# First batch group peeled out of the five engines' hardware loops, with zero-valued semaphore waits dropped by a helper

A Trainium2 kernel in raw Bass, reviewed for correctness before it was run.

## The reference

~~~python
import numpy as np
import jax
import jax.numpy as jnp
def _softmax(x, axis=-1):
    return jax.nn.softmax(x, axis=axis)
def _gelu(x):
    return jax.nn.gelu(x, approximate=True)
def _silu(x):
    return jax.nn.silu(x)
def _sigmoid(x):
    return jax.nn.sigmoid(x)
def _layernorm(x, axis=-1, eps=1e-05):
    m = jnp.mean(x, axis=axis, keepdims=True)
    v = jnp.var(x, axis=axis, keepdims=True)
    return (x - m) / jnp.sqrt(v + eps)
def _scatter_add(tgt, idx, src, axis=0):
    return tgt.at[idx].add(src)
def _segment_sum(src, seg, n):
    return jax.ops.segment_sum(src, seg, n)
kernel_name = 'mk_flamingo_gated_d1_seqx_r4_252bfd'
def setup_inputs(seed: int=0):
    np.random.seed(seed)
    _w = jnp.asarray
    def _rec_inputs():
        import jax
        import jax.numpy as jnp
        _rk = jax.random.key(seed)
        x = -0.000125 + 0.9999 * jax.random.normal(jax.random.fold_in(_rk, 1), (16, 128, 256), jnp.float32)
        _lenS = 128 - jax.random.randint(jax.random.fold_in(_rk, 7), (16,), 0, max(1, 128 // 4) + 1, jnp.int32)
        _lenS2 = 128 - jax.random.randint(jax.random.fold_in(_rk, 8), (16,), 0, max(1, 128 // 4) + 1, jnp.int32)
        _ctx_2048P = jax.random.normal(jax.random.fold_in(_rk, 11), (16, 16, 512), jnp.float32)
        _ctx_2048c = jax.random.dirichlet(jax.random.fold_in(_rk, 511), 0.3 * jnp.ones((16,), jnp.float32), (16, 128))
        _ctx_2048t = jnp.einsum('bsk,bkd->bsd', _ctx_2048c, _ctx_2048P)
        _ctx_2048t = _ctx_2048t * jax.lax.rsqrt(jnp.mean(jnp.square(_ctx_2048t)) + 1e-12) * 0.953939
        ctx_2048 = -1.39393e-06 + 0.999914 * (_ctx_2048t + 0.3 * jax.random.normal(jax.random.fold_in(_rk, 611), (16, 128, 512), jnp.float32))
        _g = jax.random.normal(jax.random.fold_in(_rk, 9001), (2, 1), jnp.float32)
        _g = jnp.sign(_g) * jnp.maximum(jnp.abs(_g), 1.0) + (_g == 0) * 1.0
        g_xattn = _g[0]
        g_ffn = _g[1]
        return (x, ctx_2048, g_xattn, g_ffn)
    x, ctx_2048, g_xattn, g_ffn = _rec_inputs()
    def _L0_xattn_setup():
        import jax, jax.numpy as jnp
        import numpy as np
        B, N, DIM = (8, 1024, 256)
        M, CTX = (64, 512)
        HEADS, DH = (16, 64)
        INNER = HEADS * DH
        EPS = 1e-06
        def _split_heads(t):
            b, n, _ = t.shape
            return t.reshape(b, n, HEADS, DH).transpose(0, 2, 1, 3)
        key = jax.random.key(seed)
        ks = jax.random.split(key, 6)
        x = jax.random.normal(ks[0], (B, N, DIM), dtype=jnp.float32)
        context = jax.random.normal(ks[1], (B, M, CTX), dtype=jnp.float32)
        Wq = jax.random.normal(ks[2], (DIM, INNER), dtype=jnp.float32) / np.sqrt(DIM)
        Wkv = jax.random.normal(ks[3], (CTX, 2 * INNER), dtype=jnp.float32) / np.sqrt(CTX)
        null_kv = jax.random.normal(ks[4], (2, DH), dtype=jnp.float32) / np.sqrt(2.0)
        Wout = jax.random.normal(ks[5], (INNER, DIM), dtype=jnp.float32) / np.sqrt(INNER)
        ln_scale = jnp.ones((DIM,), dtype=jnp.float32)
        ln_bias = jnp.zeros((DIM,), dtype=jnp.float32)
        return {'x': x, 'context': context, 'Wq': Wq, 'Wkv': Wkv, 'null_kv': null_kv, 'Wout': Wout, 'ln_scale': ln_scale, 'ln_bias': ln_bias}
    _L0_xattn_all = _L0_xattn_setup()
    _L0_xattn_in = {k: v for k, v in _L0_xattn_all.items() if k in ('Wq', 'Wkv', 'null_kv', 'Wout', 'ln_scale', 'ln_bias')}
    del _L0_xattn_all
    def _L0_ffn_setup():
        import jax, jax.numpy as jnp
        import numpy as np
        BLOCK = 32
        W_BITS = 4
        ACT_BITS = 16
        def act_qdq(x):
            qmax = 2.0 ** (ACT_BITS - 1) - 1.0
            scale = jnp.maximum(jnp.max(jnp.abs(x)) / qmax, 1e-12)
            return jnp.clip(jnp.round(x / scale), -qmax - 1.0, qmax) * scale
        def fixed_qdq_u16(x):
            scale = 1.0 / 65536.0
            return jnp.clip(jnp.round(x / scale), 0.0, 65535.0) * scale
        def lpbq_dequant(w):
            O, I = w.shape
            qmax = 2.0 ** (W_BITS - 1) - 1.0
            wb = w.reshape(O, I // BLOCK, BLOCK)
            s = jnp.maximum(jnp.max(jnp.abs(wb), axis=-1, keepdims=True) / qmax, 1e-12)
            wq = jnp.clip(jnp.round(wb / s), -qmax - 1.0, qmax) * s
            return wq.reshape(O, I)
        key = jax.random.key(seed)
        k1, k2, k3, k4 = jax.random.split(key, 4)
        B, S, H, I = (2, 1024, 256, 768)
        x = jax.random.normal(k1, (B, S, H), jnp.float32)
        w_gate = jax.random.normal(k2, (I, H), jnp.float32) * 0.02
        w_up = jax.random.normal(k3, (I, H), jnp.float32) * 0.02
        w_down = jax.random.normal(k4, (H, I), jnp.float32) * 0.02
        return {'x': x, 'w_gate': w_gate, 'w_up': w_up, 'w_down': w_down}
    _L0_ffn_all = _L0_ffn_setup()
    _L0_ffn_in = {k: v for k, v in _L0_ffn_all.items() if k in ('w_gate', 'w_up', 'w_down')}
    del _L0_ffn_all
    return {'x': x, 'ctx_2048': ctx_2048, 'g_xattn': g_xattn, 'g_ffn': g_ffn, 'L0_xattn_Wq': _L0_xattn_in['Wq'], 'L0_xattn_Wkv': _L0_xattn_in['Wkv'], 'L0_xattn_null_kv': _L0_xattn_in['null_kv'], 'L0_xattn_Wout': _L0_xattn_in['Wout'], 'L0_xattn_ln_scale': _L0_xattn_in['ln_scale'], 'L0_xattn_ln_bias': _L0_xattn_in['ln_bias'], 'L0_ffn_w_gate': _L0_ffn_in['w_gate'], 'L0_ffn_w_up': _L0_ffn_in['w_up'], 'L0_ffn_w_down': _L0_ffn_in['w_down']}
def reference(x, ctx_2048, g_xattn, g_ffn, L0_xattn_Wq, L0_xattn_Wkv, L0_xattn_null_kv, L0_xattn_Wout, L0_xattn_ln_scale, L0_xattn_ln_bias, L0_ffn_w_gate, L0_ffn_w_up, L0_ffn_w_down):
    import jax
    import jax.numpy as jnp
    def _L0_xattn_ref(x, context, Wq, Wkv, null_kv, Wout, ln_scale, ln_bias):
        import jax, jax.numpy as jnp
        import numpy as np
        B, N, DIM = (8, 1024, 256)
        M, CTX = (64, 512)
        HEADS, DH = (16, 64)
        INNER = HEADS * DH
        EPS = 1e-06
        def _split_heads(t):
            b, n, _ = t.shape
            return t.reshape(b, n, HEADS, DH).transpose(0, 2, 1, 3)
        scale = DH ** (-0.5)
        b = x.shape[0]
        q = _split_heads(jnp.einsum('bnd,df->bnf', x, Wq))
        kv = jnp.einsum('bmc,cf->bmf', context, Wkv)
        k, v = jnp.split(kv, 2, axis=-1)
        k, v = (_split_heads(k), _split_heads(v))
        nk = jnp.broadcast_to(null_kv[0], (b, HEADS, 1, DH))
        nv = jnp.broadcast_to(null_kv[1], (b, HEADS, 1, DH))
        k = jnp.concatenate((nk, k), axis=-2)
        v = jnp.concatenate((nv, v), axis=-2)
        q = q * scale
        sim = jnp.einsum('bhid,bhjd->bhij', q, k)
        attn = jax.nn.softmax(sim, axis=-1)
        out = jnp.einsum('bhij,bhjd->bhid', attn, v)
        out = out.transpose(0, 2, 1, 3).reshape(b, -1, INNER)
        out = jnp.einsum('bnf,fd->bnd', out, Wout)
        mu = jnp.mean(out, axis=-1, keepdims=True)
        var = jnp.var(out, axis=-1, keepdims=True)
        out = (out - mu) * jax.lax.rsqrt(var + EPS) * ln_scale + ln_bias
        return out
    def _L0_ffn_ref(x, w_gate, w_up, w_down):
        import jax, jax.numpy as jnp
        import numpy as np
        BLOCK = 32
        W_BITS = 4
        ACT_BITS = 16
        def act_qdq(x):
            qmax = 2.0 ** (ACT_BITS - 1) - 1.0
            scale = jnp.maximum(jnp.max(jnp.abs(x)) / qmax, 1e-12)
            return jnp.clip(jnp.round(x / scale), -qmax - 1.0, qmax) * scale
        def fixed_qdq_u16(x):
            scale = 1.0 / 65536.0
            return jnp.clip(jnp.round(x / scale), 0.0, 65535.0) * scale
        def lpbq_dequant(w):
            O, I = w.shape
            qmax = 2.0 ** (W_BITS - 1) - 1.0
            wb = w.reshape(O, I // BLOCK, BLOCK)
            s = jnp.maximum(jnp.max(jnp.abs(wb), axis=-1, keepdims=True) / qmax, 1e-12)
            wq = jnp.clip(jnp.round(wb / s), -qmax - 1.0, qmax) * s
            return wq.reshape(O, I)
        x = act_qdq(x)
        up = act_qdq(x @ lpbq_dequant(w_up).T)
        gate = act_qdq(x @ lpbq_dequant(w_gate).T)
        sig = fixed_qdq_u16(jax.nn.sigmoid(gate))
        gate = act_qdq(gate * sig)
        o = act_qdq(gate * up)
        return o @ lpbq_dequant(w_down).T
    x = x + jnp.tanh(g_xattn[0]) * _L0_xattn_ref(_layernorm(x, axis=-1), ctx_2048, L0_xattn_Wq, L0_xattn_Wkv, L0_xattn_null_kv, L0_xattn_Wout, L0_xattn_ln_scale, L0_xattn_ln_bias)
    x = x + jnp.tanh(g_ffn[0]) * _L0_ffn_ref(_layernorm(x, axis=-1), L0_ffn_w_gate, L0_ffn_w_up, L0_ffn_w_down)
    return x
_drawn_inputs = setup_inputs
def setup_inputs(seed=0):
    import zlib
    import numpy as np
    out = dict(_drawn_inputs(seed))
    spreads = {'L0_xattn_ln_scale': (1.0, 0.2), 'L0_xattn_ln_bias': (0.0, 0.1)}
    factors = {'L0_xattn_null_kv': 5.376}
    for name, (base, spread) in spreads.items():
        noise = np.random.default_rng([zlib.crc32(name.encode()), seed]).standard_normal(out[name].shape)
        drawn = base * np.exp(spread * noise) if base else spread * noise
        out[name] = jnp.asarray(drawn.astype(out[name].dtype))
    for name, factor in factors.items():
        out[name] = (out[name] * factor).astype(out[name].dtype)
    return out
~~~

## The kernel before

This version passed the check below.

Parts that the change does not touch are left out, as marked.

~~~python
from contextlib import ExitStack
import concourse.bass as bass
from concourse import mybir
ALU = mybir.AluOpType
ACT = mybir.ActivationFunctionType
AX = mybir.AxisListType
F32 = mybir.dt.float32
F32R = mybir.dt.float32r
I16 = mybir.dt.int16
U16 = mybir.dt.uint16
I32 = mybir.dt.int32
P = 128
EPS_LN = 1e-5
EPS_OUT = 1e-6
QMAX = 32767.0
WMAX = 7.0
WBLOCK = 32
MIN_SCALE = 1e-12
RSQRT_MAGIC = 1597463007.0
NEWTON = 3
TERMS = ((0, 0), (0, 1), (1, 0))
class Chain:
    def __init__(self, engine, sem, per):
        self.engine, self.sem, self.per = engine, sem, per
    def start(self, call):
        self.base, self.k = call * self.per, 0
    def link(self, ins):
        self.k += 1
        ins.then_inc(self.sem, 1)
        self.engine.wait_ge(self.sem, self.base + self.k)
    def end(self):
        assert self.k == self.per, (self.k, self.per)
def gated_cross_attention_ffn(nc, x, ctx, g_xattn, g_ffn, Wq, Wkv, null_kv, Wout, ln_scale, ln_bias,
                              w_gate, w_up, w_down, out):
    B, S, D = x.shape
    C = ctx.shape[2]
    INNER = Wq.shape[1]
    DH = null_kv.shape[1]
    HEADS = INNER // DH
    I = w_gate.shape[0]
    GB = 2
    NG = B // GB
    TG = GB * S
    KD, KC, KF = D // P, C // P, INNER // P
    NS = KF
    KI = I // P
    NT = B * S // P
    QW = S + 2
    NK = S + 1
    VW = 3 * DH
    SCALE = float(DH) ** -0.5
    PRO = ["X", "Ca", "Cb"] + [f"Q{c}" for c in range(NS)] + ["V00", "V10", "V01", "V11", "X", "Ca", "Cb", "W"]
    BODY = ["Q0", "Q1", "Q2", "Q3", "Q4", "Q5", "V00", "Q6", "V10", "Q7", "V01", "V11", "X", "Ca", "Cb", "W"]
    PENULT = [u for u in BODY if u not in ("X", "Ca", "Cb")]
    FINAL = [f"F{i}" for i in range(9)] + ["W"]
    LOOPED = NG - 2
    def units(g):
        if isinstance(g, str):
            return PRO, 0, 0
        if isinstance(g, int) and g == NG - 1:
            n = LOOPED * len(BODY) + len(PENULT)
            return FINAL, len(PRO) + n, len(PRO) - 1 + n - (NG - 1)
        seq = PENULT if isinstance(g, int) and g == LOOPED else BODY
        return seq, g * len(BODY) + len(PRO), g * (len(BODY) - 1) + len(PRO) - 1
    def parity(g, pos):
        if isinstance(g, str) or isinstance(g, int):
            return (units(g)[1] + pos) % 2
        return (len(PRO) + pos) % 2
    ATT_UNITS = len(PRO) + LOOPED * len(BODY) + len(PENULT) + len(FINAL)
    x_t = x.rearrange("b s d -> s b d")
    ctx_t = ctx.rearrange("b s d -> s b d")
    out_t = out.rearrange("b s d -> s b d")
    x2_dram = nc.dram_tensor("x2_scratch", (B, S, D), F32, kind="Internal").ap()
    x2_t = x2_dram.rearrange("b s d -> s b d")
    keep, att, ffn = ExitStack(), ExitStack(), ExitStack()
    with keep:
        stack = [keep]
        def sb(name, shape, dt=F32):
            return stack[0].enter_context(nc.sbuf_tensor(name, shape, dt))
        def sem(name):
            return keep.enter_context(nc.semaphore(name))
# ... lines 82 to 119 left out
        NST = 4
        STW = 1024
# ... lines 122 to 132 left out
        NBK = I * D // P // WBLOCK
# ... lines 134 to 154 left out
        CH = 1024
        NCH = KI * B * S // CH
# ... lines 157 to 169 left out
        bank = [keep.enter_context(nc.psum_tensor(f"bank{i}", [P, 512], F32)) for i in range(8)]
# ... lines 171 to 209 left out
        NPC = len(pieces)
        READY_Q, READY_K, READY_V = KD, KD + KC, KD + 2 * KC
# ... lines 212 to 215 left out
        def unit_view(kind, hl):
# ... lines 217 to 223 left out
            if kind[0] == "C":
                b = "ab".index(kind[1])
                return ctxT[hl][:, :, b * S:(b + 1) * S]
            i = int(kind[1])
            m, r = i // 3, i % 3
            if m < 2:
                return (wg, wu)[m][hl][:, :, 2 * r * P:(2 * r + 2) * P]
            return wd[hl][:, 2 * r:2 * r + 2, :]
        def unit_psum(kind, bk):
            if kind[0] == "Q":
                return bk[:, :].rearrange("p (a s) -> p a s", s=S)
            if kind[0] == "V":
                return bk[:, :].rearrange("p (c a d) -> p c a d", a=2, d=DH)
            if kind[0] == "C":
                return bk[:, :].rearrange("p (a s) -> p a s", s=S)
            return bk[:, :].rearrange("p (a s) -> p a s", s=2 * P)
        @block.sync
        def _(sp):
            sp.dma_start(xa[:, :, :], x_t[:, 0:GB, :]).then_inc(x_in, 16)
            sp.dma_start(craw[:, :, :], ctx_t[:, 0:GB, :]).then_inc(ctx_in, 16)
            for i, (_, src, _, fold) in enumerate(pieces):
                if i >= NST:
                    sp.wait_ge(wsplit_lo, i - NST + 1)
                sp.dma_start(stage_view(i, fold), src).then_inc(stage_in[i % NST], 16)
                if i == 6:
                    sp.wait_ge(unit_done, 1)
                    sp.dma_start(xa[:, :, :], x_t[:, GB:2 * GB, :]).then_inc(x_in, 16)
                if i == 7:
                    sp.wait_ge(unit_done, 3)
                    sp.dma_start(craw[:, :, :], ctx_t[:, GB:2 * GB, :]).then_inc(ctx_in, 16)
            def group_loads(g):
                if not isinstance(g, int):
                    sp.wait_ge(unit_done, g * len(BODY) + len(PRO) - 3)
                    sp.dma_start(xa[:, :, :], x_t[:, bass.ds((g + 2) * GB, GB), :]).then_inc(x_in, 16)
                    sp.wait_ge(unit_done, g * len(BODY) + len(PRO) - 1)
                    sp.dma_start(craw[:, :, :], ctx_t[:, bass.ds((g + 2) * GB, GB), :]).then_inc(ctx_in, 16)
                sp.wait_ge(x2_read, g)
                sp.dma_start(xr[:, :, :], x_t[:, bass.ds(g * GB, GB), :]).then_inc(xres_in, 16)
            def group_store(g):
                sp.wait_ge(x2_ready, g + 1)
                src = x2all[:, g * GB:(g + 1) * GB, :] if isinstance(g, int) and g == NG - 1 else y[:, :, :]
                sp.dma_start(x2_t[:, bass.ds(g * GB, GB), :], src).then_inc(x2_out, 16)
            with sp.Fori(0, LOOPED) as g:
                group_loads(g)
                group_store(g)
            group_loads(NG - 2)
            group_store(NG - 2)
            group_loads(NG - 1)
            sp.wait_ge(unit_done, units(NG - 1)[1])
            for m in range(3):
                if m:
                    sp.wait_ge(fw_ready, m)
                    sp.wait_ge(unit_done, units(NG - 1)[1] + 3 * m)
                sp.dma_start(fraw[:, :, :].rearrange("p n w -> p (n w)").rearrange(
                    "p (j h) -> p j h", j=(KI, KI, 2)[m]), fw_r[m]).then_inc(fraw_in, 16)
            sp.wait_ge(x2_out, 16 * (NG - 1))
            sp.dma_start(x2all[:, 0:(NG - 1) * GB, :], x2_t[:, 0:(NG - 1) * GB, :]).then_inc(x2all_in, 16)
            group_store(NG - 1)
            sp.wait_ge(x2_out, 16 * NG)
            sp.wait_ge(xi_ready, NT // 2)
            def load_residual(t):
                sp.dma_start(xres[:, t % 2, :, :], x2_t[:, 2 * t:2 * t + 2, :]).then_inc(xres_ld[t % 2], 16)
            load_residual(0)
            load_residual(1)
            for t in range(NT // 2):
                sp.wait_ge(y_ready, t + 1)
                sp.dma_start(out_t[:, 2 * t:2 * t + 2, :], yout[:, t % 2, :, :]).then_inc(y_out[t % 2], 16)
                if t + 2 < NT // 2:
                    load_residual(t + 2)
            for i in range(2):
                sp.wait_ge(y_out[i], 16 * (NT // 4))
        @block.tensor
        def _(pe):
            mm = nc.tensor.matmul
            def unit(g, pos):
# ... lines 299 to 338 left out
                elif kind[0] == "C":
                    b = "ab".index(kind[1])
                    n = (0 if pos < 3 else 1) if isinstance(g, str) else g + 2
                    if b == 0:
                        pe.wait_ge(ctx_in, (n + 1) * 16)
# ... lines 344 to 346 left out
                elif kind[0] == "F":
                    i = int(kind[1])
                    m, r = i // 3, i % 3
                    if r == 0:
                        pe.wait_ge(fw_ready, m + 1)
                    wf = fraw[:, :, :].rearrange("p n w -> p (n w)")
                    for a in range(2):
                        for b in range(2):
                            src = ((2 * r + b) * D + a * P) if m < 2 else (b * I + (2 * r + a) * P)
                            last = nc.tensor.transpose(bk[:, (2 * a + b) * P:(2 * a + b + 1) * P],
                                                       wf[:, src:src + P], ident[:, :])
                elif isinstance(g, str):
                    pe.wait_ge(null_ready, 2)
                    pe.wait_ge(wsplit_lo, NPC)
                    for k in range(KF):
                        for i, (a, w) in enumerate(TERMS):
                            last = mm(bk[0:HEADS, 0:D], nvr[a][:, k, :], wout[w][:, k, :],
                                      start=(k == 0 and i == 0), stop=(k == KF - 1 and i == len(TERMS) - 1))
                else:
                    pe.wait_ge(ot_lo, g * NS + NS)
                    pe.wait_ge(pt_lo, g * (NS + 1) + NS + 1)
                    pe.wait_ge(w_free, g + 1)
                    for b in range(GB):
                        o = bk[:, b * D:(b + 1) * D]
                        for k in range(KF):
                            for i, (a, w) in enumerate(TERMS):
                                mm(o, oT[a][:, k, b * S:(b + 1) * S], wout[w][:, k, :],
                                   start=(k == 0 and i == 0), stop=False)
                        for i, (a, w) in enumerate(TERMS):
                            last = mm(o, nullT[a][:, b * S:(b + 1) * S], wnull[w][:, :],
                                      start=False, stop=(i == len(TERMS) - 1))
                last.then_inc(unit_done, 1)
            def scores(g, c):
                if not (isinstance(g, int) and g == 0):
                    pe.wait_ge(exp_done, g * NS + c - 1)
                for b in range(GB):
                    for i, (a, w) in enumerate(TERMS):
                        for h in range(2):
                            rows = slice(h * DH, (h + 1) * DH)
                            last = mm(score_bank[c % 2][h][:, b * QW:(b + 1) * QW], qk[a][rows, c, b, 0:S],
                                      qk[w][rows, c, GB + b, 0:QW], start=(i == 0), stop=(i == len(TERMS) - 1))
                last.then_inc(scores_done, 1)
            def prob_transposes(g, c):
                pe.wait_ge(norm_done, g * NS + c + 1)
                pe.wait_ge(pt_lo, g * (NS + 1) + c)
                for u in range(4):
                    last = nc.tensor.transpose(pt_bank[:, u * P:(u + 1) * P], probs[:, c % 2, u, 0:S], ident[:, :])
                last.then_inc(pt_done, 1)
            def null_transposes(g):
                pe.wait_ge(pnull_done, g * NS + NS)
                pe.wait_ge(pt_lo, g * (NS + 1) + NS)
                for b in range(GB):
                    last = nc.tensor.transpose(pt_bank[0:HEADS, b * S:(b + 1) * S], pnull[:, b, :], ident[:, :])
                last.then_inc(pt_done, 1)
            def values(g, c):
                pe.wait_ge(pt_lo, g * (NS + 1) + c + 1)
                pe.wait_ge(ot_lo, g * NS + c)
                for b in range(GB):
                    n = 0
                    for h in range(2):
                        for a, w in TERMS:
                            last = mm(pv_bank[:, b * S:(b + 1) * S], v[a][:, b, c, h * DH:h * DH + P],
                                      pT[w][:, 2 * h + b, :], start=(n == 0), stop=(n == 5))
                            n += 1
                last.then_inc(pv_done, 1)
            for pos in range(len(PRO)):
                unit("pro", pos)
                if PRO[pos] == "Q7":
                    pe.wait_ge(null_ready, 1)
                    scores(0, 0)
            def group(g):
                final = isinstance(g, int) and g == NG - 1
                pos = 0
                seq = units(g)[0]
                for c in range(NS):
                    if c + 1 < NS:
                        scores(g, c + 1)
                    todo = [seq[pos]] if final else [s for s in (f"Q{c}", {5: "V00", 6: "V10"}.get(c)) if s]
                    for s in todo:
                        assert seq[pos] == s
# ... lines 427 to 429 left out
                    if c:
                        values(g, c - 1)
                if not final:
                    scores(g + 1, 0)
                values(g, NS - 1)
                while pos < len(seq):
                    if seq[pos] in ("X", "W") and (seq[pos] == "X" or "X" not in seq):
                        null_transposes(g)
                    unit(g, pos)
                    pos += 1
            pe.wait_ge(vzero, 1)
            with pe.Fori(0, LOOPED) as g:
                group(g)
            group(NG - 2)
            group(NG - 1)
            def global_max(n):
                pe.wait_ge(gm_t, 2 * n + 1)
                nc.tensor.transpose(bank[0][0:1, 0:P], small[:, 0:1], ident[:, :]).then_inc(gm_1, 1)
                pe.wait_ge(gm_t, 2 * n + 2)
                mm(bank[1][:, 0:1], ones[:, :], small[0:1, 1:2], start=True, stop=True).then_inc(gm_b, 1)
            global_max(0)
# ... lines 451 to 491 left out
        def _(act):
            act_copy = ACT.Copy
            def high(dst, src, scale=1.0):
                return nc.scalar.activation(dst, src, act_copy, scale=scale)
            act.wait_ge(const_in, 16 * 6)
            nc.scalar.activation(gates[:, :], gates[:, :], ACT.Tanh).then_inc(tanh_done, 1)
            def split(g, pos):
                seq, first, _ = units(g)
                kind = seq[pos]
                if kind == "W":
                    if isinstance(g, str):
                        act.wait_ge(unit_done, first + pos + 1)
                        high(wnull[0][:, :], unit_bank[parity(g, pos)][0:HEADS, 0:D]).then_inc(unit_hi, 1)
                    return
                act.wait_ge(unit_done, first + pos + 1)
                high(unit_view(kind, 0), unit_psum(kind, unit_bank[parity(g, pos)])).then_inc(unit_hi, 1)
            def exps(g, c):
                act.wait_ge(max_done, g * NS + c + 1)
                if not (isinstance(g, int) and g == 0):
                    if c == 0:
                        act.wait_ge(pt_done, g * (NS + 1) - 2)
                    else:
                        act.wait_ge(pt_done, g * (NS + 1) + (c - 1 if c > 1 else 0))
                    act.wait_ge(pnull_done, g * NS + c - 1)
                for u in range(4):
                    h, b = u // 2, u % 2
                    last = nc.scalar.activation(probs[:, c % 2, u, 0:NK],
                                                score_bank[c % 2][h][:, b * QW:b * QW + NK], ACT.Exp,
                                                bias=nmax[:, c % 2, u:u + 1], accum_out=rowsum[:, c % 2, u:u + 1])
                last.then_inc(exp_done, 1)
            def prob_high(g, c):
                act.wait_ge(pt_done, g * (NS + 1) + c + 1)
                act.wait_ge(pv_done, g * NS + c)
                high(pT[0][:, :, :], pt_bank[:, :].rearrange("p (u s) -> p u s", u=4)).then_inc(pt_hi, 1)
            def out_high(g, c):
                act.wait_ge(pv_done, g * NS + c + 1)
                high(oT[0][:, c, :], pv_bank[:, 0:TG]).then_inc(ot_hi, 1)
            npos = [0]
            for i, (dst, _, f, fold) in enumerate(pieces):
                if i in (READY_Q, READY_K - 1):
                    for _ in range(2 if i == READY_Q else 1):
                        split("pro", npos[0])
                        npos[0] += 1
                act.wait_ge(stage_in[i % NST], 16 * (i // NST + 1))
                high(dst[0], stage_view(i, fold), f).then_inc(wsplit_hi, 1)
                if i >= READY_K and PRO[npos[0]] != "V00":
                    split("pro", npos[0])
                    npos[0] += 1
            while npos[0] < len(PRO):
                split("pro", npos[0])
                if PRO[npos[0]] == "Q7":
                    exps(0, 0)
                npos[0] += 1
            def group(g):
                final = isinstance(g, int) and g == NG - 1
                seq, pos = units(g)[0], 0
                for c in range(NS):
                    if c + 1 < NS:
                        exps(g, c + 1)
                    for s in ([0] if final else [s for s in (f"Q{c}", {5: "V00", 6: "V10"}.get(c)) if s]):
                        split(g, pos)
                        pos += 1
                    prob_high(g, c)
                    if c:
                        out_high(g, c - 1)
                if not final:
                    exps(g + 1, 0)
                out_high(g, NS - 1)
                while pos < len(seq):
                    if seq[pos] in ("X", "W") and (seq[pos] == "X" or "X" not in seq):
                        act.wait_ge(pt_done, g * (NS + 1) + NS + 1)
                        high(nullT[0][:, :], pt_bank[0:HEADS, 0:TG]).then_inc(pt_hi, 1)
                    split(g, pos)
                    pos += 1
            with act.Fori(0, LOOPED) as g:
                group(g)
            group(NG - 2)
            group(NG - 1)
            for t in range(NT // 2):
                act.wait_ge(xi_ready, t + 1)
                if t >= 2:
                    act.wait_ge(xt_done, t - 1)
                high(xf[:, t % 2, :, :], xi[:, t % 2, :, :]).then_inc(xf_ready, 1)
                if t >= 1:
                    act.wait_ge(xt_done, t)
                    high(xT[0][:, :, (t - 1) * TG:t * TG],
                         unit_bank[(t - 1) % 2][:, :].rearrange("p (k s) -> p k s", k=KD)).then_inc(xt_hi, 1)
            t = NT // 2
            act.wait_ge(xt_done, t)
            high(xT[0][:, :, (t - 1) * TG:t * TG],
                 unit_bank[(t - 1) % 2][:, :].rearrange("p (k s) -> p k s", k=KD)).then_inc(xt_hi, 1)
            def gu(m, n):
                tg, j = n // KI, n % KI
                q = m * 4 * KI + n
                act.wait_ge(gu_done, q + 1)
                nc.scalar.activation((gate, up)[m][:, j, tg * 512:(tg + 1) * 512], bank[2 + q % 4][:, :],
                                     act_copy).then_inc(gu_out, 1)
# ... lines 589 to 591 left out
            up_c = up[:, :, :].rearrange("p j t -> p (j t)")
            act.wait_ge(x2_out, 16 * NG)
            for q in range(NCH):
                gu(1, 2 * q)
                gu(1, 2 * q + 1)
                act.wait_ge(gi_ready, q + 1)
                if q >= 2:
                    act.wait_ge(si_ready, q - 1)
                nc.scalar.activation(tsg[:, q % 2, :], tgi[:, q % 2, :], ACT.Sigmoid,
                                     scale=small[:, 10:11]).then_inc(sg_ready, 1)
            for q in range(NCH):
                if q == 0:
                    act.wait_ge(scale_ready, 2)
                if q >= 2:
                    act.wait_ge(o_ready, q - 1)
                nc.scalar.activation(tui[:, q % 2, :], up_c[:, q * CH:(q + 1) * CH], act_copy,
                                     scale=small[:, 12:13]).then_inc(ui_ready, 1)
            for n in range(4 * KI):
                act.wait_ge(oi_ready, n + 1)
                tg, j = n // KI, n % KI
                if tg >= 2 and j == 0:
                    act.wait_ge(down_done, 4 * (tg - 1))
                high(oI[0][:, tg % 2, j, :], tgi[:, n % 2, 0:512]).then_inc(oh_ready, 1)
        @block.vector
        def _(dve):
            V = nc.vector
# ... lines 618 to 633 left out
            NRS = 2 + 3 * NEWTON
# ... lines 635 to 652 left out
            def split(g, pos):
# ... lines 654 to 656 left out
                if kind == "W":
                    if isinstance(g, str):
                        dve.wait_ge(unit_hi, split_first + pos + 1)
                        low(wnull[1][:, :], bk[0:HEADS, 0:D], wnull[0][:, :]).then_inc(w_free, 1)
                    else:
                        attention_out(g, bk, first + pos)
                    return
                n = split_first + pos + 1
                dve.wait_ge(unit_hi, n if isinstance(g, str) else n + 1)
                low(unit_view(kind, 1), unit_psum(kind, bk), unit_view(kind, 0)).then_inc(unit_lo, 1)
            def attention_out(g, bk, number):
                lastg = isinstance(g, int) and g == NG - 1
                dve.wait_ge(unit_done, number + 1)
                ln2.start(g)
                for b in range(GB):
                    last = V.bn_stats(bn[:, 2 + b, :], bk[:, b * D:(b + 1) * D])
                ln2.link(last)
                settle()
                for b in range(GB):
                    last = V.bn_aggr(mv[:, 2 + b, :], bn[:, 2 + b, :])
                ln2.link(last)
                rsqrt(ln2.link, mv[:, 2:4, 1], [rs[:, 4 + i, :] for i in range(3)], EPS_OUT)
                dst = x2all[:, g * GB:(g + 1) * GB, :] if lastg else y[:, :, :]
                dve.wait_ge(const_ready, 1)
                dve.wait_ge(x2_out, g * 16)
                for b in range(GB):
                    last = V.tensor_scalar(dst[:, b, :], bk[:, b * D:(b + 1) * D], mv[:, 2 + b, 0:1],
                                           rs[:, 4, b:b + 1], ALU.subtract, ALU.mult)
                last.then_inc(w_free, 1)
                dve.wait_ge(w_free, g + 2)
                for b in range(GB):
                    last = V.tensor_tensor(dst[:, b, :], dst[:, b, :], gs[:, :], ALU.mult)
                ln2.link(last)
                dve.wait_ge(xgb_ready, g + 1)
                ln2.link(V.tensor_tensor(dst, dst, xr[:, :, :], ALU.add))
                for b in range(GB):
                    last = V.bn_stats(bn[:, 2 + b, :], dst[:, b, :])
                V.tensor_reduce(x2_max[:, bass.ds(g * GB, GB)], dst, AX.X, ALU.max).then_inc(x2_read, 1)
                V.tensor_reduce(x2_min[:, bass.ds(g * GB, GB)], dst, AX.X, ALU.min).then_inc(x2_ready, 1)
                ln2.link(last)
# ... lines 697 to 703 left out
            def maxima(g, c):
                dve.wait_ge(scores_done, g * NS + c + 1)
                for h in range(2):
                    last = V.tensor_reduce(nmax[:, c % 2, 2 * h:2 * h + 2],
                                           score_bank[c % 2][h][:, 0:GB * QW].rearrange(
                                               "p (b s) -> p b s", b=GB)[:, :, 0:NK],
                                           AX.X, ALU.max, negate=True)
                last.then_inc(max_done, 1)
            def inverse_sums(g, c):
                dve.wait_ge(exp_done, g * NS + c + 1)
                V.reciprocal(rinv[:, c % 2, :], rowsum[:, c % 2, :]).then_inc(rinv_done, 1)
            def prob_low(g, c):
                dve.wait_ge(pt_hi, g * (NS + 1) + c + 1)
                low(pT[1][:, :, :], pt_bank[:, :].rearrange("p (u s) -> p u s", u=4), pT[0][:, :, :]).then_inc(pt_lo, 1)
            def out_low(g, c):
                dve.wait_ge(ot_hi, g * NS + c + 1)
                low(oT[1][:, c, :], pv_bank[:, 0:TG], oT[0][:, c, :]).then_inc(ot_lo, 1)
            V.memset(ones[:, :], 1.0)
            V.memset(nkw[:, :, :], 0.0).then_inc(prep_chain, 1)
# ... lines 723 to 745 left out
            for i, (dst, _, f, fold) in enumerate(pieces):
# ... lines 747 to 753 left out
                low(dst[1], stage_view(i, fold), dst[0], f).then_inc(wsplit_lo, 1)
                if i >= READY_K and PRO[npos[0]] != "V00":
                    split("pro", npos[0])
                    npos[0] += 1
            while npos[0] < len(PRO):
                if PRO[npos[0]] == "V00":
                    ln_input(1)
                split("pro", npos[0])
                if PRO[npos[0]] == "Q7":
                    maxima(0, 0)
                    inverse_sums(0, 0)
                npos[0] += 1
            def group(g):
                final = isinstance(g, int) and g == NG - 1
                seq, pos = units(g)[0], 0
                for c in range(NS):
                    if c + 1 < NS:
                        maxima(g, c + 1)
                        inverse_sums(g, c + 1)
                    for s in ([0] if final else [s for s in (f"Q{c}", {5: "V00", 6: "V10"}.get(c)) if s]):
                        split(g, pos)
                        pos += 1
                    prob_low(g, c)
                    if c:
                        out_low(g, c - 1)
                    if c == 5 and not isinstance(g, int):
                        ln_input(g + 2)
                if not final:
                    maxima(g + 1, 0)
                    inverse_sums(g + 1, 0)
                out_low(g, NS - 1)
                while pos < len(seq):
                    if seq[pos] in ("X", "W") and (seq[pos] == "X" or "X" not in seq):
                        dve.wait_ge(pt_hi, g * (NS + 1) + NS + 1)
                        low(nullT[1][:, :], pt_bank[0:HEADS, 0:TG], nullT[0][:, :]).then_inc(pt_lo, 1)
                    split(g, pos)
                    pos += 1
# ... lines 791 to 795 left out
                dve.wait_ge(fchain, 3 * m + 1)
                V.tensor_scalar(fs[:, 0, :], fs[:, 0, :], 1.0 / WMAX, MIN_SCALE, ALU.mult, ALU.max).then_inc(fchain, 1)
                dve.wait_ge(fchain, 3 * m + 2)
                V.reciprocal(fs[:, 1, :], fs[:, 0, :]).then_inc(fchain, 1)
                dve.wait_ge(fchain, 3 * m + 3)
                bc = [fs[:, i, :].rearrange("p (n o) -> p n o", o=1).to_broadcast([P, NBK, WBLOCK]) for i in range(2)]
                V.tensor_tensor(fint[:, :, :], fraw[:, :, :], bc[1], ALU.mult).then_inc(fint_ready, 1)
                dve.wait_ge(fint_ready, m + 1)
                V.tensor_tensor(fraw[:, :, :], fint[:, :, :], bc[0], ALU.mult).then_inc(fw_ready, 1)
            with dve.Fori(0, LOOPED) as g:
                group(g)
            group(NG - 2)
            g = NG - 1
            seq, pos = units(g)[0], 0
            for c in range(NS):
                if c + 1 < NS:
                    maxima(g, c + 1)
                    inverse_sums(g, c + 1)
                if c == 0:
# ... lines 815 to 822 left out
            out_low(g, NS - 1)
            while pos < len(seq):
                if seq[pos] == "W":
                    dve.wait_ge(pt_hi, g * (NS + 1) + NS + 1)
                    low(nullT[1][:, :], pt_bank[0:HEADS, 0:TG], nullT[0][:, :]).then_inc(pt_lo, 1)
                split(g, pos)
                pos += 1
# ... lines 830 to 941 left out
        def _(pool):
            G = nc.gpsimd
            row = lambda a: a.rearrange("(o n) -> o n", o=1)
            G.memset(ident[:, :], 0.0).then_inc(ident_zero, 1)
            pool.wait_ge(ident_zero, 1)
            G.affine_select(out=ident[:, :], in_=ident[:, :], compare_op=ALU.not_equal, fill=1.0, base=0,
                            pattern=[[-1, P]], channel_multiplier=1).then_inc(ident_ready, 1)
            pool.dma_start(gates[:, 0:1], row(g_xattn).to_broadcast([P, 1])).then_inc(const_in, 16)
            pool.dma_start(gates[:, 1:2], row(g_ffn).to_broadcast([P, 1])).then_inc(const_in, 16)
            pool.dma_start(gs[:, :], row(ln_scale).to_broadcast([P, D])).then_inc(const_in, 16)
            pool.dma_start(gb[:, :], row(ln_bias).to_broadcast([P, D])).then_inc(const_in, 16)
            with nc.allow_non_contiguous_dma(reason="one null key and value, 128 numbers"):
                for h in range(2):
                    pool.dma_start(ncol[h * DH:(h + 1) * DH, :], null_kv.rearrange("t d -> d t")).then_inc(const_in, 16)
            for i in range(2):
                last = G.memset(v[i][:, :, :, DH:2 * DH].bitcast(F32), 0.0)
            last.then_inc(vzero, 1)
            def normalise(g, c):
                pool.wait_ge(rinv_done, g * NS + c + 1)
                G.tensor_tensor(probs[:, c % 2, :, 0:S], probs[:, c % 2, :, 0:S],
                                rinv[:, c % 2, :].rearrange("p (u o) -> p u o", o=1).to_broadcast([P, 4, S]),
                                ALU.mult).then_inc(norm_done, 1)
                if c == 0 and not (isinstance(g, int) and g == 0):
                    pool.wait_ge(pt_done, g * (NS + 1))
                G.tensor_tensor(pnull[:, :, 2 * c:2 * c + 2].rearrange("p b h -> p h b"),
                                probs[:, c % 2, :, S].rearrange("p (h b) -> p h b", h=2),
                                rinv[:, c % 2, :].rearrange("p (h b) -> p h b", h=2), ALU.mult).then_inc(pnull_done, 1)
            normalise(0, 0)
            pool.wait_ge(const_ready, 1)
            def group(g):
                for c in range(1, NS):
                    if c == 4:
                        pool.wait_ge(xres_in, 16 * (g + 1))
                        G.tensor_tensor(xr[:, :, :], xr[:, :, :],
                                        gb[:, :].rearrange("p (o d) -> p o d", o=1).to_broadcast([P, GB, D]),
                                        ALU.add).then_inc(xgb_ready, 1)
                    normalise(g, c)
                if not (isinstance(g, int) and g == NG - 1):
                    normalise(g + 1, 0)
            with pool.Fori(0, LOOPED) as g:
                group(g)
            group(NG - 2)
            g = NG - 1
            for c in range(1, NS):
                if c == 4:
                    pool.wait_ge(xres_in, 16 * (g + 1))
                    G.tensor_tensor(xr[:, :, :], xr[:, :, :],
                                    gb[:, :].rearrange("p (o d) -> p o d", o=1).to_broadcast([P, GB, D]),
                                    ALU.add).then_inc(xgb_ready, 1)
                normalise(g, c)
            gate_c = gate[:, :, :].rearrange("p j t -> p (j t)")
            pool.wait_ge(scale_ready, 1)
            for q in range(NCH):
                if q >= 2:
                    pool.wait_ge(p_ready, q - 1)
                G.tensor_scalar(tgi[:, q % 2, :], gate_c[:, q * CH:(q + 1) * CH], small[:, 11:12], 1.0,
                                ALU.mult, ALU.mult).then_inc(gi_ready, 1)
            pool.wait_ge(scale_ready, 3)
            for q in range(NCH):
                if q >= 2:
                    pool.wait_ge(o_ready, q - 1)
                G.tensor_scalar(tpi[:, q % 2, :], gate_c[:, q * CH:(q + 1) * CH], small[:, 16:17], 1.0,
                                ALU.mult, ALU.mult).then_inc(pi_ready, 1)
_INS = ['x', 'ctx_2048', 'g_xattn', 'g_ffn', 'L0_xattn_Wq', 'L0_xattn_Wkv', 'L0_xattn_null_kv', 'L0_xattn_Wout',
        'L0_xattn_ln_scale', 'L0_xattn_ln_bias', 'L0_ffn_w_gate', 'L0_ffn_w_up', 'L0_ffn_w_down']
def kernel(**inputs):
    import numpy as _np
    import concourse.bacc as _bacc
    from concourse import mybir as _mybir
    from concourse.bass_utils import run_bass_kernel_spmd as _run
    nc = _bacc.Bacc("TRN2", target_bir_lowering=False, num_devices=1)
    arrays, args = {}, []
    for name in _INS:
        a = _np.ascontiguousarray(inputs[name])
        arrays[f"in_{name}"] = a
        args.append(nc.dram_tensor(f"in_{name}", a.shape, _mybir.dt.from_np(a.dtype), kind="ExternalInput").ap())
    shape = arrays["in_x"].shape
    args.append(nc.dram_tensor("out_0", shape, _mybir.dt.float32, kind="ExternalOutput").ap())
# ... lines 1020 to 1022 left out
~~~

## The change

The change takes batch group 0 out of each engine's `Fori` and emits it as straight-line code through `group(0)` (on the sync engine through `group_loads(0)` and `group_store(0)`), so the loops run over groups 1 to `LOOPED - 1`. With `g` a Python integer, the waits of the first group become constants, and the new `wait` helper omits those whose target is zero or less. `feeds(g)` replaces the test on the type of `g`, so that the peeled group still loads and normalises the inputs of group 2.

~~~diff
--- before.py
+++ after.py
@@ -18,8 +18,11 @@
 MIN_SCALE = 1e-12
 RSQRT_MAGIC = 1597463007.0
 NEWTON = 3
 TERMS = ((0, 0), (0, 1), (1, 0))
+def wait(engine, sem, value):
+    if not isinstance(value, int) or value > 0:
+        engine.wait_ge(sem, value)
 class Chain:
     def __init__(self, engine, sem, per):
         self.engine, self.sem, self.per = engine, sem, per
     def start(self, call):
@@ -65,9 +68,10 @@
     def parity(g, pos):
         if isinstance(g, str) or isinstance(g, int):
             return (units(g)[1] + pos) % 2
         return (len(PRO) + pos) % 2
-    ATT_UNITS = len(PRO) + LOOPED * len(BODY) + len(PENULT) + len(FINAL)
+    def feeds(g):
+        return not isinstance(g, int) or g < LOOPED
     x_t = x.rearrange("b s d -> s b d")
     ctx_t = ctx.rearrange("b s d -> s b d")
     out_t = out.rearrange("b s d -> s b d")
     x2_dram = nc.dram_tensor("x2_scratch", (B, S, D), F32, kind="Internal").ap()
@@ -251,20 +255,22 @@
                 if i == 7:
                     sp.wait_ge(unit_done, 3)
                     sp.dma_start(craw[:, :, :], ctx_t[:, GB:2 * GB, :]).then_inc(ctx_in, 16)
             def group_loads(g):
-                if not isinstance(g, int):
+                if feeds(g):
                     sp.wait_ge(unit_done, g * len(BODY) + len(PRO) - 3)
                     sp.dma_start(xa[:, :, :], x_t[:, bass.ds((g + 2) * GB, GB), :]).then_inc(x_in, 16)
                     sp.wait_ge(unit_done, g * len(BODY) + len(PRO) - 1)
                     sp.dma_start(craw[:, :, :], ctx_t[:, bass.ds((g + 2) * GB, GB), :]).then_inc(ctx_in, 16)
-                sp.wait_ge(x2_read, g)
+                wait(sp, x2_read, g)
                 sp.dma_start(xr[:, :, :], x_t[:, bass.ds(g * GB, GB), :]).then_inc(xres_in, 16)
             def group_store(g):
                 sp.wait_ge(x2_ready, g + 1)
                 src = x2all[:, g * GB:(g + 1) * GB, :] if isinstance(g, int) and g == NG - 1 else y[:, :, :]
                 sp.dma_start(x2_t[:, bass.ds(g * GB, GB), :], src).then_inc(x2_out, 16)
-            with sp.Fori(0, LOOPED) as g:
+            group_loads(0)
+            group_store(0)
+            with sp.Fori(1, LOOPED) as g:
                 group_loads(g)
                 group_store(g)
             group_loads(NG - 2)
             group_store(NG - 2)
@@ -362,10 +368,10 @@
                         for i, (a, w) in enumerate(TERMS):
                             last = mm(bk[0:HEADS, 0:D], nvr[a][:, k, :], wout[w][:, k, :],
                                       start=(k == 0 and i == 0), stop=(k == KF - 1 and i == len(TERMS) - 1))
                 else:
-                    pe.wait_ge(ot_lo, g * NS + NS)
-                    pe.wait_ge(pt_lo, g * (NS + 1) + NS + 1)
+                    wait(pe, ot_lo, g * NS + NS)
+                    wait(pe, pt_lo, g * (NS + 1) + NS + 1)
                     pe.wait_ge(w_free, g + 1)
                     for b in range(GB):
                         o = bk[:, b * D:(b + 1) * D]
                         for k in range(KF):
@@ -377,9 +383,9 @@
                                       start=False, stop=(i == len(TERMS) - 1))
                 last.then_inc(unit_done, 1)
             def scores(g, c):
                 if not (isinstance(g, int) and g == 0):
-                    pe.wait_ge(exp_done, g * NS + c - 1)
+                    wait(pe, exp_done, g * NS + c - 1)
                 for b in range(GB):
                     for i, (a, w) in enumerate(TERMS):
                         for h in range(2):
                             rows = slice(h * DH, (h + 1) * DH)
@@ -387,21 +393,21 @@
                                       qk[w][rows, c, GB + b, 0:QW], start=(i == 0), stop=(i == len(TERMS) - 1))
                 last.then_inc(scores_done, 1)
             def prob_transposes(g, c):
                 pe.wait_ge(norm_done, g * NS + c + 1)
-                pe.wait_ge(pt_lo, g * (NS + 1) + c)
+                wait(pe, pt_lo, g * (NS + 1) + c)
                 for u in range(4):
                     last = nc.tensor.transpose(pt_bank[:, u * P:(u + 1) * P], probs[:, c % 2, u, 0:S], ident[:, :])
                 last.then_inc(pt_done, 1)
             def null_transposes(g):
-                pe.wait_ge(pnull_done, g * NS + NS)
-                pe.wait_ge(pt_lo, g * (NS + 1) + NS)
+                wait(pe, pnull_done, g * NS + NS)
+                wait(pe, pt_lo, g * (NS + 1) + NS)
                 for b in range(GB):
                     last = nc.tensor.transpose(pt_bank[0:HEADS, b * S:(b + 1) * S], pnull[:, b, :], ident[:, :])
                 last.then_inc(pt_done, 1)
             def values(g, c):
-                pe.wait_ge(pt_lo, g * (NS + 1) + c + 1)
-                pe.wait_ge(ot_lo, g * NS + c)
+                wait(pe, pt_lo, g * (NS + 1) + c + 1)
+                wait(pe, ot_lo, g * NS + c)
                 for b in range(GB):
                     n = 0
                     for h in range(2):
                         for a, w in TERMS:
@@ -437,9 +443,10 @@
                         null_transposes(g)
                     unit(g, pos)
                     pos += 1
             pe.wait_ge(vzero, 1)
-            with pe.Fori(0, LOOPED) as g:
+            group(0)
+            with pe.Fori(1, LOOPED) as g:
                 group(g)
             group(NG - 2)
             group(NG - 1)
             def global_max(n):
@@ -508,24 +515,24 @@
             def exps(g, c):
                 act.wait_ge(max_done, g * NS + c + 1)
                 if not (isinstance(g, int) and g == 0):
                     if c == 0:
-                        act.wait_ge(pt_done, g * (NS + 1) - 2)
+                        wait(act, pt_done, g * (NS + 1) - 2)
                     else:
-                        act.wait_ge(pt_done, g * (NS + 1) + (c - 1 if c > 1 else 0))
-                    act.wait_ge(pnull_done, g * NS + c - 1)
+                        wait(act, pt_done, g * (NS + 1) + (c - 1 if c > 1 else 0))
+                    wait(act, pnull_done, g * NS + c - 1)
                 for u in range(4):
                     h, b = u // 2, u % 2
                     last = nc.scalar.activation(probs[:, c % 2, u, 0:NK],
                                                 score_bank[c % 2][h][:, b * QW:b * QW + NK], ACT.Exp,
                                                 bias=nmax[:, c % 2, u:u + 1], accum_out=rowsum[:, c % 2, u:u + 1])
                 last.then_inc(exp_done, 1)
             def prob_high(g, c):
-                act.wait_ge(pt_done, g * (NS + 1) + c + 1)
-                act.wait_ge(pv_done, g * NS + c)
+                wait(act, pt_done, g * (NS + 1) + c + 1)
+                wait(act, pv_done, g * NS + c)
                 high(pT[0][:, :, :], pt_bank[:, :].rearrange("p (u s) -> p u s", u=4)).then_inc(pt_hi, 1)
             def out_high(g, c):
-                act.wait_ge(pv_done, g * NS + c + 1)
+                wait(act, pv_done, g * NS + c + 1)
                 high(oT[0][:, c, :], pv_bank[:, 0:TG]).then_inc(ot_hi, 1)
             npos = [0]
             for i, (dst, _, f, fold) in enumerate(pieces):
                 if i in (READY_Q, READY_K - 1):
@@ -558,13 +565,14 @@
                     exps(g + 1, 0)
                 out_high(g, NS - 1)
                 while pos < len(seq):
                     if seq[pos] in ("X", "W") and (seq[pos] == "X" or "X" not in seq):
-                        act.wait_ge(pt_done, g * (NS + 1) + NS + 1)
+                        wait(act, pt_done, g * (NS + 1) + NS + 1)
                         high(nullT[0][:, :], pt_bank[0:HEADS, 0:TG]).then_inc(pt_hi, 1)
                     split(g, pos)
                     pos += 1
-            with act.Fori(0, LOOPED) as g:
+            group(0)
+            with act.Fori(1, LOOPED) as g:
                 group(g)
             group(NG - 2)
             group(NG - 1)
             for t in range(NT // 2):
@@ -677,9 +685,9 @@
                 ln2.link(last)
                 rsqrt(ln2.link, mv[:, 2:4, 1], [rs[:, 4 + i, :] for i in range(3)], EPS_OUT)
                 dst = x2all[:, g * GB:(g + 1) * GB, :] if lastg else y[:, :, :]
                 dve.wait_ge(const_ready, 1)
-                dve.wait_ge(x2_out, g * 16)
+                wait(dve, x2_out, g * 16)
                 for b in range(GB):
                     last = V.tensor_scalar(dst[:, b, :], bk[:, b * D:(b + 1) * D], mv[:, 2 + b, 0:1],
                                            rs[:, 4, b:b + 1], ALU.subtract, ALU.mult)
                 last.then_inc(w_free, 1)
@@ -709,9 +717,9 @@
                                                "p (b s) -> p b s", b=GB)[:, :, 0:NK],
                                            AX.X, ALU.max, negate=True)
                 last.then_inc(max_done, 1)
             def inverse_sums(g, c):
-                dve.wait_ge(exp_done, g * NS + c + 1)
+                wait(dve, exp_done, g * NS + c + 1)
                 V.reciprocal(rinv[:, c % 2, :], rowsum[:, c % 2, :]).then_inc(rinv_done, 1)
             def prob_low(g, c):
                 dve.wait_ge(pt_hi, g * (NS + 1) + c + 1)
                 low(pT[1][:, :, :], pt_bank[:, :].rearrange("p (u s) -> p u s", u=4), pT[0][:, :, :]).then_inc(pt_lo, 1)
@@ -775,9 +783,9 @@
                         pos += 1
                     prob_low(g, c)
                     if c:
                         out_low(g, c - 1)
-                    if c == 5 and not isinstance(g, int):
+                    if c == 5 and feeds(g):
                         ln_input(g + 2)
                 if not final:
                     maxima(g + 1, 0)
                     inverse_sums(g + 1, 0)
@@ -801,9 +809,10 @@
                 bc = [fs[:, i, :].rearrange("p (n o) -> p n o", o=1).to_broadcast([P, NBK, WBLOCK]) for i in range(2)]
                 V.tensor_tensor(fint[:, :, :], fraw[:, :, :], bc[1], ALU.mult).then_inc(fint_ready, 1)
                 dve.wait_ge(fint_ready, m + 1)
                 V.tensor_tensor(fraw[:, :, :], fint[:, :, :], bc[0], ALU.mult).then_inc(fw_ready, 1)
-            with dve.Fori(0, LOOPED) as g:
+            group(0)
+            with dve.Fori(1, LOOPED) as g:
                 group(g)
             group(NG - 2)
             g = NG - 1
             seq, pos = units(g)[0], 0
@@ -961,9 +970,9 @@
                 G.tensor_tensor(probs[:, c % 2, :, 0:S], probs[:, c % 2, :, 0:S],
                                 rinv[:, c % 2, :].rearrange("p (u o) -> p u o", o=1).to_broadcast([P, 4, S]),
                                 ALU.mult).then_inc(norm_done, 1)
                 if c == 0 and not (isinstance(g, int) and g == 0):
-                    pool.wait_ge(pt_done, g * (NS + 1))
+                    wait(pool, pt_done, g * (NS + 1))
                 G.tensor_tensor(pnull[:, :, 2 * c:2 * c + 2].rearrange("p b h -> p h b"),
                                 probs[:, c % 2, :, S].rearrange("p (h b) -> p h b", h=2),
                                 rinv[:, c % 2, :].rearrange("p (h b) -> p h b", h=2), ALU.mult).then_inc(pnull_done, 1)
             normalise(0, 0)
@@ -977,9 +986,10 @@
                                         ALU.add).then_inc(xgb_ready, 1)
                     normalise(g, c)
                 if not (isinstance(g, int) and g == NG - 1):
                     normalise(g + 1, 0)
-            with pool.Fori(0, LOOPED) as g:
+            group(0)
+            with pool.Fori(1, LOOPED) as g:
                 group(g)
             group(NG - 2)
             g = NG - 1
             for c in range(1, NS):
~~~

## The check

The check is the build for the chip, then a run in the instruction-level simulator with its race detector on. The run must end, and the outputs must be finite and agree with the reference within bounds. The ways it can end:

A. it passes
B. a data race: two accesses to the same memory (SBUF, PSUM or DRAM) that nothing orders, a PSUM bank conflict among them
C. a semaphore race: a wait that different increments can meet, or an increment or clear that is not ordered with a wait and can change what the wait sees
D. deadlock or hang: instructions wait on each other for ever, whether the build finds the cycle, the simulator stops, or the run times out
E. NaN or inf turns up in an output or on the way
F. wrong values: finite, but they differ from the reference by more than the check allows
G. a read of memory that was never written or still holds another tile's data, or an access out of bounds
H. the build refuses the kernel: no space, an operand or instruction that the hardware rules do not allow, or a check of the builder such as low-precision accumulation
I. the chip stops the program with an error

## The review, before the run

With B=16 and GB=2 there are NG=8 groups, LOOPED=6 and NS=8. The groups run as 0, then 1..5 in the loop, then 6 and 7. Every test of the form `isinstance(g, int)` must be checked again, because group 0 now arrives as the integer 0 and not as a loop value.

**Unit numbering: safe.** `units(0)` returns `BODY`, 19 and 18, which is what the loop formula gave. `parity` becomes `(19 + pos) % 2`, unchanged.

**Loads and feeds: safe.** `feeds(0)` is true and `feeds(6)` and `feeds(7)` are false. `group_loads(0)` therefore still fetches group 2 after unit_done 16 and 18, and DVE still calls `ln_input(2)`. Counts of x_in, ctx_in, xres_in and x2_out are unchanged. The body of `ln_input` is not shown.

**Dropped zero waits: safe.** `wait` omits only constant targets of zero or less, such as `wait(sp, x2_read, 0)` and `wait(pe, pt_lo, 0)`. These never blocked. No increment was removed, so no wait loses its supplier and no deadlock appears.

**Guards on group 0.** `scores`, `exps` and `normalise` carry `if not (isinstance(g, int) and g == 0)` or its equivalent. Before the change only the prologue called them with the integer 0, and only with c=0. Inside the loop the first trip had a loop value for `g`, so its waits were emitted. Now `group(0)` calls `scores(0, 1..7)` and `exps(0, 1..7)`, and the whole guarded block is skipped.

- `scores(0, c)` loses `exp_done >= c - 1`. PE has already passed `prob_transposes(0, c-2)`, which waits for `norm_done >= c - 1`. That implies rinv_done, which implies exp_done. The score banks stay ordered.
- `exps(0, c)` loses `pt_done >= c - 1`. ACT has already run `prob_high(0, c-2)`, whose wait is `pt_done >= c - 1`. Columns 0:S of `probs` stay ordered, as does `rowsum`.
- `exps(0, c)` also loses `pnull_done >= c - 1`. This wait needs a substitute.
- `normalise` tests c=0 as well, so the integer 0 changes nothing for c of 1 or more.

**pnull_done with numbers.** Take c=2. `exps(0, 2)` writes `probs[:, 0, u, 0:NK]`, and NK=S+1 includes column S. The second POOL operation of `normalise(0, 0)` reads `probs[:, 0, :, S]`. It follows the operation that increments norm_done and signals only `pnull_done`.

Before `exps(0, 2)`, ACT has seen pt_done 1, which gives norm_done 1. It has also seen max_done 3, which comes from scores(0, 2), issued on PE before `prob_transposes(0, 1)`. So norm_done 2, the next increment of norm_done, is not implied. The only other reader of pnull_done is `null_transposes`, at the end of the group. No chain puts the pnull read before the ACT write, and this repeats for c=2..7.

The same gap reaches `rinv`. `inverse_sums(0, 2)` rewrites `rinv[:, 0, :]`, which that POOL operation also reads. Its order came through exp_done from the lost wait.

In simulated time the small POOL read probably finishes long before, so values would likely be right. Engines order only through semaphores, as the Trainium skill's "Trainium Architecture — The Big Picture" says, and a detector that follows those edges should report the pair.

**Later groups: safe.** `exps(1, 0)` at the end of group 0 has g=1, so it waits for pt_done 7 and pnull_done 7. `Chain.start(0)` gives base 0, and links wait for 1 and up.

**Numerics, shapes, layouts.** Untouched. `bass.ds` with integers was already used for groups 6 and 7. `ATT_UNITS` is deleted, and no visible line uses it.

Least trust: the group-0 guard in `exps`, around the `pnull_done` wait.

Chances: A 0.09, B 0.83, C 0.01, D 0.02, E 0.005, F 0.01, G 0.005, H 0.025, I 0.005.

Forecast: B

## The result

The version failed with a data race.

~~~text
RaceCondition: Single-core race (core 0)
WRITE(probs) without proper synchronization with prior op READ(probs) which is Pool instruction #17, but this WRITE is only synchronized with Pool instructions through #16.
Prior Instruction I-5622 :  PL TensorTensor out=[dt.float32@pnull_set:[[32, 128], [1, 2], [16, 2]]] in=[dt.float32@probs_set+128:[[1040, 128], [130, 4]], dt.float32@rinv_set:[[8, 128], [1, 4]]] op=AluOpType.mult  update:S[pnull_done]++1
Current Instruction I-3300 : ACT Activation wait:S[max_done]>=3 out=[dt.float32@probs_set:[[1040, 128], [1, 129]], dt.float32@rowsum_set:[[8, 128], [1, 1]]] in=[dt.float32@bank0_set:[[512, 128], [1, 129]], dt.float32@nmax_set:[[8, 128], [1, 1]], 1, 0] func=ActivationFunctionType.Exp 
~~~

## The repair

A later version passed the same check. Against the failing version:

~~~diff
--- before.py
+++ after.py
@@ -377,20 +377,19 @@
                         for k in range(KF):
                             for i, (a, w) in enumerate(TERMS):
                                 mm(o, oT[a][:, k, b * S:(b + 1) * S], wout[w][:, k, :],
                                    start=(k == 0 and i == 0), stop=False)
                         for i, (a, w) in enumerate(TERMS):
                             last = mm(o, nullT[a][:, b * S:(b + 1) * S], wnull[w][:, :],
                                       start=False, stop=(i == len(TERMS) - 1))
                 last.then_inc(unit_done, 1)
             def scores(g, c):
-                if not (isinstance(g, int) and g == 0):
-                    wait(pe, exp_done, g * NS + c - 1)
+                wait(pe, exp_done, g * NS + c - 1)
                 for b in range(GB):
                     for i, (a, w) in enumerate(TERMS):
                         for h in range(2):
                             rows = slice(h * DH, (h + 1) * DH)
                             last = mm(score_bank[c % 2][h][:, b * QW:(b + 1) * QW], qk[a][rows, c, b, 0:S],
                                       qk[w][rows, c, GB + b, 0:QW], start=(i == 0), stop=(i == len(TERMS) - 1))
                 last.then_inc(scores_done, 1)
             def prob_transposes(g, c):
                 pe.wait_ge(norm_done, g * NS + c + 1)
@@ -508,19 +507,19 @@
                 if kind == "W":
                     if isinstance(g, str):
                         act.wait_ge(unit_done, first + pos + 1)
                         high(wnull[0][:, :], unit_bank[parity(g, pos)][0:HEADS, 0:D]).then_inc(unit_hi, 1)
                     return
                 act.wait_ge(unit_done, first + pos + 1)
                 high(unit_view(kind, 0), unit_psum(kind, unit_bank[parity(g, pos)])).then_inc(unit_hi, 1)
             def exps(g, c):
                 act.wait_ge(max_done, g * NS + c + 1)
-                if not (isinstance(g, int) and g == 0):
+                if not (isinstance(g, int) and g == 0 and c < 2):
                     if c == 0:
                         wait(act, pt_done, g * (NS + 1) - 2)
                     else:
                         wait(act, pt_done, g * (NS + 1) + (c - 1 if c > 1 else 0))
                     wait(act, pnull_done, g * NS + c - 1)
                 for u in range(4):
                     h, b = u // 2, u % 2
                     last = nc.scalar.activation(probs[:, c % 2, u, 0:NK],
                                                 score_bank[c % 2][h][:, b * QW:b * QW + NK], ACT.Exp,
~~~

## Which parts matter

Each of these was run through the same check:

- only the part of the repair at lines 386 to 387 (from `if not (isinstance(g, int) and g == 0):`) of the failing version: failed with a data race, as before
- only the part of the repair at lines 517 to 517 (from `if not (isinstance(g, int) and g == 0):`) of the failing version: passed the check

## Why

**The fault.** After its wait on max_done, `exps` tests `if not (isinstance(g, int) and g == 0):`. Only under that test does it emit its waits on pt_done and pnull_done.

Before the change, the only call with the integer 0 was the prologue's `exps(0, 0)`, which has nothing earlier in `probs` to protect. The first group ran inside `act.Fori(0, LOOPED)` with a loop value for `g`, so its waits were emitted. The change adds `group(0)`, which calls `exps(0, 1)` to `exps(0, 7)` with a plain integer. The old test now removes all their waits on those two semaphores. The `wait` helper drops only targets of zero or less and never gets the chance to decide here.

**The message, read with numbers.** The ACT instruction waits for `max_done>=3`. With `g * NS + c + 1`, that is g=0, c=2. It writes `probs_set` at offset 0 for 129 elements, which is half `c % 2` = 0, u=0, columns 0 to 128.

The Pool instruction writes `pnull_set` at offset 0, so its c is 0. It reads `probs_set+128` with `[130, 4]`, which is column S of the four rows of half 0. It is the second operation of `normalise(0, 0)`, and it updates only `pnull_done`. Element 128 of row u=0 is in both accesses.

What ACT had seen by then:
- `prob_high(0, 0)` waited for pt_done 1. The transposes behind that count waited for norm_done 1, which the first operation of `normalise(0, 0)` raises.
- The wait on max_done 3 adds no later Pool signal.

So ACT is ordered after the Pool operation that raised norm_done, but not after the one behind it. This fits "only synchronized with Pool instructions through #16" against a prior read that is #17.

The lost wait for c=2 was `pnull_done >= 0 * 8 + 2 - 1 = 1`, exactly the increment of that read.

**The repair.** The change at line 517 adds `and c < 2` to the guard. For c=2 to 7 of group 0, the waits `pnull_done >= c - 1` come back. Each one covers the column-S read by `normalise(0, c - 2)`, the last Pool read of the same half of `probs`. The run with this part alone passed. It is a cure: a real semaphore edge now lies between the read and the overwrite.

The restored pt_done wait goes with it, but `prob_high(0, c - 2)` already makes ACT wait for the same count. By the code, pnull_done is the wait that matters; the two were not run apart.

The exemption for c=0 and c=1 is harmless. Their pt_done and pnull_done targets are -2, -1, 0 and 0, which `wait` would drop anyway.

The change at lines 386 to 387, in `scores`, has nothing to do with the fault. Alone it still failed with a data race. It restores `exp_done >= c - 1`, which says nothing of Pool's later read. Without it the check passed, because `prob_transposes(0, c - 2)` already orders PE after that exp through norm_done and rinv_done.

**Not settled.** The tool names one pair only. By the code the same gap exists for c=3 to 7. It also exists for `rinv`, which `inverse_sums(0, 2)` overwrites while the same Pool operation may still read it. Those pairs were never reported separately. The restored wait also orders `rinv`, because `inverse_sums` waits for the exp.

## On a chip

It could do harm, though in usual timing probably not: the Pool operation touches only four elements per partition, while ACT must first wait for transposes and a copy out of PSUM. The engines order only through semaphores, and the Trainium skill's "SBUF — State Buffer" says a Vector instruction that holds the shared port pair can block a Pool instruction completely. If the read came late, the product stored in `pnull` for head pair 0 would use an exponential of head pair 2, and nothing in the kernel would notice; this rests on the code and that page, and no chip run is shown.

## The review in hindsight

The forecast was right, and it named the exact pair. The step that decided it was asking of every `isinstance(g, int)` test who calls it with the integer 0 now. The review then tried to replace each lost wait by another chain.

That second step told the harmless losses from the harmful one. It closed `scores` through norm_done and the pt_done wait through `prob_high`. It found that `pnull_done` had no substitute, because the column-S read "follows the operation that increments norm_done and signals only `pnull_done`". The runs of the parts agree: the `scores` change is neither sufficient nor needed, and the `exps` change is enough.

The further gap on `rinv` follows from the code, but the tool never printed it. No real flaw is seen.

## What to carry to other kernels

When a loop's first trip is peeled into straight-line code, look at every test on the type or value of the loop index. A guard written for one prologue call may now cover a whole trip and remove its waits.
For each wait with a target above zero that disappears, find another chain that reaches the same instruction's own increment, or that of a later compute instruction or an explicit drain on the same engine. A signal from the instruction just before it on the same engine does not cover it, as the #16 and #17 of this message show.
